# A change to a kernel

A Trainium2 kernel in Tile. Each change is traced through the code before it is run; then its result is given, and at the end why.

## The inputs

From the reference program:

~~~python
kernel_name = 'mk_xattn_ffn_d2_seqx_r4_4ac187'
~~~

The reference program's inputs, by name, type and shape:

~~~text
x: float32 [4, 1024, 256]
ctx_1024: float32 [4, 64, 256]
L0_xattn_conv_w: float32 [4, 256, 256]
L0_xattn_conv_b: float32 [256]
L0_ffn_routing_W: float32 [8, 256]
L0_ffn_expert_bias: float32 [8]
L0_ffn_sW1: float32 [256, 128]
L0_ffn_sb1: float32 [128]
L0_ffn_sW2: float32 [128, 256]
L0_ffn_sb2: float32 [256]
L0_ffn_rW1: float32 [8, 256, 128]
L0_ffn_rb1: float32 [8, 128]
L0_ffn_rW2: float32 [8, 128, 256]
L0_ffn_rb2: float32 [8, 256]
L1_xattn_Wq: float32 [256, 1024]
L1_xattn_bq: float32 [1024]
L1_xattn_Wk: float32 [256, 1024]
L1_xattn_bk: float32 [1024]
L1_xattn_Wv: float32 [256, 1024]
L1_xattn_bv: float32 [1024]
L1_xattn_Wo: float32 [1024, 256]
L1_xattn_bo: float32 [256]
L1_ffn_Wr: float32 [256, 8]
L1_ffn_W1: float32 [8, 256, 384]
L1_ffn_W2: float32 [8, 384, 256]
L1_ffn_W3: float32 [8, 256, 384]
~~~

## The kernel

This version passes the check below. Parts that the changes do not touch are left out, as marked.

~~~python
import math
from contextlib import ExitStack
import concourse.bass as bass
import concourse.tile as tile
from concourse import mybir
from concourse._compat import with_exitstack
from concourse.masks import make_identity
F32 = mybir.dt.float32
I32 = mybir.dt.int32
AF = mybir.ActivationFunctionType
ALU = mybir.AluOpType
AX = mybir.AxisListType
P = 128
B, T, D = 4, 1024, 256
NC = D // P
S = 64
GT = 4
GN = GT * P
E = 8
CONV = 512
RATE = 4
COMP = S // RATE
HEADS, HD = 16, 64
HP = HEADS // 2
HK = HEADS * S
HID = 384
NH = HID // P
# ... lines 28 to 39 stand in the diff
    for _ in main:
        next(side, None)
    for _ in side:
        pass
@with_exitstack
def kernel_body(
    ctx: ExitStack,
    tc: tile.TileContext,
    x: bass.AP,
    mem: bass.AP,
    conv_w: bass.AP,
    conv_b: bass.AP,
    routing_wT: bass.AP,
    expert_bias: bass.AP,
    sW1: bass.AP,
    sW2: bass.AP,
    rW1: bass.AP,
    rW2: bass.AP,
    b1T: bass.AP,
    sb2: bass.AP,
    rb2: bass.AP,
    WqT: bass.AP,
    bqT: bass.AP,
    Wk: bass.AP,
    bkT: bass.AP,
    Wv: bass.AP,
    bvT: bass.AP,
    Wo: bass.AP,
    bo: bass.AP,
    Wr: bass.AP,
    W1: bass.AP,
    W2: bass.AP,
    W3: bass.AP,
    out: bass.AP,
# ... lines 74 to 80 stand in the diff
    ps_o = ctx.enter_context(tc.tile_pool(name="ps_o", bufs=2, space=bass.MemoryType.PSUM))
    route = ctx.enter_context(tc.tile_pool(name="route", bufs=1))
    w0_stack = ctx.enter_context(ExitStack())
# ... lines 84 to 92 stand in the diff
    class Scratch:
        def __init__(self, b):
            self.b, self.at = b, 0
        def tile(self, shape, dtype, tag, name):
            dims = dict(zip("abc", shape[1:]))
            ap = spare(self.b, self.at, math.prod(dims.values()))[: shape[0]]
            self.at += math.prod(dims.values())
            return ap.rearrange(f"p ({' '.join(dims)}) -> p {' '.join(dims)}", **dims)
    def mm_tile(name):
# ... lines 102 to 108 stand in the diff
        xs = work0.tile([P, GT, D], F32, tag="xs", name=f"xs_{b}_{h}", bufs=3)
        lo, end = (COMP, CONV) if h == 0 else (CONV + S, T)
        full = (GT - 1) * P
        nc.sync.dma_start(xs[:, : GT - 1, :], x[b, lo : lo + full, :].rearrange("(j p) d -> p j d", p=P))
        nc.sync.dma_start(xs[: end - lo - full, GT - 1, :], x[b, lo + full : end, :])
        if h == 1:
            nc.sync.dma_start(xs[P - S :, GT - 1, :], mem[b])
        nc.sync.dma_start(xres[b][h], rows[b, h])
        xs_tiles[b, h] = xs
    l0_order = [(b, 1) for b in range(B)] + [(b, 0) for b in range(B)]
    for k in range(3):
        load_group(*l0_order[k])
    w1_0 = wpool.tile([P, E, NC, P], F32, tag="w1_0", name="w1_0")
    w2_0 = wpool.tile([P, E, D], F32, tag="w2_0", name="w2_0")
    b2_0 = wpool.tile([P, E, D], F32, tag="b2_0", name="b2_0")
    sw1 = work0.tile([P, NC, P], F32, tag="sw1", name="sw1", bufs=1)
# ... lines 125 to 128 left out
    rw_0 = work0.tile([P, NC, E], F32, tag="rw_0", name="rw_0", bufs=1)
# ... lines 130 to 135 left out
    nc.scalar.dma_start(sb2_r, sb2.unsqueeze(0))
# ... lines 137 to 140 left out
    half_c = const.tile([P, 2 * B * GT * 2], F32, tag="half_c", name="half_c")
    nc.gpsimd.memset(half_c, 0.5)
    before = const.tile([P, E, E], F32, tag="before", name="before")
# ... lines 144 to 146 left out
    wr_1 = const.tile([P, NC, E], F32, tag="wr_1", name="wr_1")
# ... lines 148 to 150 left out
    ones = const.tile([P, P], F32, tag="ones", name="ones")
    nc.gpsimd.memset(ones, 1.0)
    tri = const.tile([P, P], F32, tag="tri", name="tri")
    nc.gpsimd.memset(tri, 1.0)
    nc.gpsimd.affine_select(
        out=tri, in_=tri, compare_op=ALU.is_gt, fill=0.0, base=0, pattern=[[1, P]], channel_multiplier=-1
    )
    cap_c = const.tile([P, GT, E], F32, tag="cap_c", name="cap_c")
    for e in range(E):
        nc.gpsimd.memset(cap_c[:, :, e : e + 1], float(e * CAP))
    tile_i = const.tile([P, TILES], I32, tag="tile_i", name="tile_i")
    nc.gpsimd.iota(tile_i, [[1, TILES]], base=0, channel_multiplier=0)
    tile_n = const.tile([P, TILES], F32, tag="tile_n", name="tile_n")
    nc.gpsimd.tensor_copy(tile_n, tile_i)
    row_i = const.tile([P, 1], I32, tag="row_i", name="row_i")
    nc.gpsimd.iota(row_i, [[0, 1]], base=0, channel_multiplier=1)
    row_n = const.tile([P, 1], F32, tag="row_n", name="row_n")
    nc.gpsimd.tensor_copy(row_n, row_i)
    token_i = const.tile([P, 2 * B, GT], I32, tag="token_i", name="token_i")
    nc.gpsimd.iota(token_i.rearrange("p g j -> p (g j)"), [[P, 2 * B * GT]], base=0, channel_multiplier=1)
    last_rstd = []
    def ln_begin(src, parts, name):
# ... lines 173 to 176 left out
        n = len(parts)
        if min(parts) < P:
            nc.vector.memset(mv, 0.0)
        for j, p in enumerate(parts):
# ... lines 181 to 185 left out
    def ln_end(dst, src, parts, name, state, on_act=False):
        mv, rstd = state
        n = len(parts)
        if on_act:
            shift = small.tile([P, GT], F32, tag="shift", name=f"shift_{name}", bufs=4)
            nc.vector.scalar_tensor_tensor(shift[:, :n], mv[:, :n, 0], -1.0, rstd[:, :n], ALU.mult, ALU.mult)
            for j, p in enumerate(parts):
                nc.scalar.activation(
                    dst[:p, j, :], src[:p, j, :], AF.Identity, bias=shift[:p, j : j + 1], scale=rstd[:p, j : j + 1]
                )
            return
        for j, p in enumerate(parts):
            nc.vector.tensor_scalar(
                dst[:p, j, :], src[:p, j, :], mv[:p, j, 0:1], rstd[:p, j : j + 1], ALU.subtract, ALU.mult
# ... lines 200 to 207 stand in the diff
                nc.tensor.transpose(tr[:, j * P : (j + 1) * P], xn[:, j, c * P : (c + 1) * P], ident)
            nc.scalar.copy(xnT[:, c, :], tr)
        return xnT
    def gate_logits(xnT, w, name):
        ps = mm_tile(f"gl_{name}")
        for j in range(GT):
            for c in range(NC):
                nc.tensor.matmul(
                    ps[:, j * E : (j + 1) * E],
                    xnT[:, c, j * P : (j + 1) * P],
                    w[:, c, :],
                    start=(c == 0),
                    stop=(c == NC - 1),
                )
        return ps[:, : GT * E].rearrange("p (j e) -> p j e", e=E)
    def top2(a, name, each):
# ... lines 224 to 226 left out
        aj = a.unsqueeze(2).to_broadcast([P, GT, E, E])
        ae = a.unsqueeze(3).to_broadcast([P, GT, E, E])
        nc.vector.tensor_tensor(gt, aj, ae, ALU.is_gt)
        nc.vector.tensor_tensor(eq, aj, ae, ALU.is_equal)
        nc.vector.tensor_tensor(eq, eq, before.unsqueeze(1).to_broadcast([P, GT, E, E]), ALU.mult)
        nc.vector.tensor_tensor(gt, gt, eq, ALU.add)
        nc.vector.tensor_reduce(sel, gt, AX.X, ALU.add)
        for k in range(2):
# ... lines 235 to 242 stand in the diff
            self.n, self.pool = n, pool
            self.extra = EXTRA[n]
            self.xsorted = tc.dram_tile([ROWS, D + self.extra], F32, name=f"xsorted{n}")
            if self.extra:
                self.pos = self.keep([P, TILES], "pos")
            self.zero = self.keep([P, D + self.extra], "zero") if zero is None else zero
            nc.gpsimd.memset(self.zero, 0.0)
            self.pads = self.zero[:, D:]
            if not self.extra:
                self.ysorted = tc.dram_tile([TILES * P, D], F32, name=f"ysorted{n}")
                self.yrow = self.keep([P, 2 * B, GT, 2], "yrow", I32)
            self.choice = self.keep([P, 2 * B, GT, 2, E], "choice")
            self.row_of = self.keep([P, 2 * B, GT, 2], "row_of")
            self.logit = self.keep([P, 2 * B, GT, 2], "logit")
# ... lines 257 to 269 stand in the diff
        def keep(self, shape, name, dtype=F32):
# ... lines 271 to 277 stand in the diff
        yield
        cum = small.tile([P, GT, E], F32, tag="cum", name=f"cum_{name}")
        total = layer.keep([P, E], f"taken_{g}_")
        taken = layer.taken[-1]
        nc.vector.tensor_copy(cum[:, 0, :], taken)
        for j in range(GT):
            nc.vector.tensor_tensor(cum[:, j + 1, :] if j < GT - 1 else total, cum[:, j, :], sel[:, j, :], ALU.add)
        layer.taken.append(total)
        l2 = small.tile([P, GT, 2, E], F32, tag="l2", name=f"l2_{name}", bufs=1)
        nc.vector.tensor_tensor(l2, each, lg.unsqueeze(2).to_broadcast([P, GT, 2, E]), ALU.mult)
        nc.vector.tensor_reduce(layer.logit[:, g], l2, AX.X, ALU.add)
        ps = o_tile(f"rank_{name}")[:, : GT * E]
        nc.tensor.matmul(ps, tri, sel.rearrange("p j e -> p (j e)"), start=True, stop=False)
        nc.tensor.matmul(ps, ones, cum.rearrange("p j e -> p (j e)"), start=False, stop=True)
        yield
        place = small.tile([P, GT, E], F32, tag="place", name=f"place_{name}")
        nc.vector.tensor_tensor(place, ps.rearrange("p (j e) -> p j e", e=E), cap_c, ALU.add)
        mine = small.tile([P, GT, 2, E], F32, tag="mine", name=f"mine_{name}", bufs=1)
        nc.vector.tensor_tensor(mine, each, place.unsqueeze(2).to_broadcast([P, GT, 2, E]), ALU.mult)
        nc.vector.tensor_reduce(layer.row_of[:, g], mine, AX.X, ALU.add)
        slot = small.tile([P, GT, 2], I32, tag="slot", name=f"slot_{name}", bufs=3)
        nc.vector.tensor_copy(slot, layer.row_of[:, g])
        yield
        for j in range(GT):
            with tc.issue_after(last_rstd[-1].ins):
                for k in range(2):
                    dma = nc.gpsimd.indirect_dma_start(
                        out=layer.xsorted,
                        out_offset=bass.IndirectOffsetOnAxis(ap=slot[:, j, k : k + 1], axis=0),
# ... lines 307 to 313 stand in the diff
        for k in range(2):
            y = pool.tile([P, D], F32, tag="yk", name=f"yk{layer.n}_{g}{j}{k}", bufs=6)
            with tc.issue_after(last_rstd[-1].ins):
                nc.gpsimd.indirect_dma_start(
                    out=y,
                    out_offset=None,
                    in_=layer.ysorted,
                    in_offset=bass.IndirectOffsetOnAxis(ap=layer.yrow[:, g, j, k : k + 1], axis=0),
                )
# ... lines 323 to 329 stand in the diff
        for c in range(NC):
            nc.sync.dma_start(w1_0[:, :, c, :], rW1[:, c * P : (c + 1) * P, :].rearrange("e p f -> p e f"))
        tr = o_tile("b1r")[:E, :P]
        nc.tensor.transpose(tr, b1_c[:, :E], ident)
        b1r = spare(1, E * P, P)[:E]
        nc.scalar.copy(b1r, tr)
        yield
        nc.sync.dma_start(w2_0, rW2.rearrange("e p d -> p e d"))
        nc.sync.dma_start(b2_0, rb2.partition_broadcast(P))
        with tc.issue_after(last_rstd[-1].ins):
            for c in range(NC):
                nc.gpsimd.tensor_tensor(w1_0[:, :, c, :], w1_0[:, :, c, :], lastrow, ALU.subtract)
            nc.gpsimd.dma_start(w1_0[P - 1 :, :, NC - 1, :], b1r)
    def l0_memory(i):
        b, h = l0_order[i]
        xs = xs_tiles[b, h]
        parts = [P] * (GT - 1) + [P - COMP if h == 0 else P - S]
        state = ln_begin(xs, parts, f"m{i}")
        yield
        ln_end(xs, xs, parts, f"m{i}", state, on_act=True)
    def l0_norm(i):
        b, h = l0_order[i]
        xg, xs = xres[b][h], xs_tiles.pop((b, h))
        nc.vector.tensor_tensor(xg, xg, xs, ALU.add)
        xn = work0.tile([P, GT, D], F32, tag="xn", name=f"xn_a{i}", bufs=3)
        state = ln_begin(xg, [P] * GT, f"a{i}")
        yield
        ln_end(xn, xg, [P] * GT, f"a{i}", state, on_act=True)
        ready[0, i] = (xn, transposed(xn, f"a{i}", work0))
    def l0_logits(i):
        xn, xnT = ready.pop((0, i))
        gl = gate_logits(xnT, rw_0, f"a{i}")
        nc.gpsimd.memset(xn[:, :, D - 1 :], 1.0)
        ps = mm_tile(f"h_a{i}")
        for c in range(NC):
            nc.tensor.matmul(ps, sw1[:, c, :], xnT[:, c, :], start=(c == 0), stop=(c == NC - 1))
        sig = work0.tile([P, GN], F32, tag="sig", name=f"sig_a{i}")
        nc.scalar.activation(sig, ps, AF.Sigmoid, bias=sb1_c)
        ready[0, i] = (xn, gl, ps, sig)
    def l0_route(i):
        b, h = l0_order[i]
        xn, gl, ps, sig = ready.pop((0, i))
        lg = small.tile([P, GT, E], F32, tag="lg", name=f"lg_a{i}")
        nc.vector.tensor_tensor(lg, gl, eb_0.unsqueeze(1).to_broadcast([P, GT, E]), ALU.add)
        hT = work0.tile([P, GN], F32, tag="hT", name=f"hT_a{i}")
        nc.vector.scalar_tensor_tensor(hT, ps, sb1_c, sig, ALU.add, ALU.mult)
        ready[0, i] = hT
        yield
        yield from route_group(layer0, 2 * b + h, lg, xn, f"a{i}")
    def l0_shared(i):
        b, h = l0_order[i]
        xg, hT = xres[b][h], ready.pop((0, i))
        sums = []
        for j in range(0, GT, 2):
            po = mm_tile(f"y_a{i}_{j}")
            for k in range(2):
# ... lines 386 to 388 left out
                nc.tensor.matmul(y, ones[:1, :], sb2_r, start=False, stop=True)
            sums.append((po, xg[:, j : j + 2, :].rearrange("p j d -> p (j d)")))
        for po, both in sums:
            yield
            nc.vector.tensor_tensor(both, po, both, ALU.add)
# ... lines 394 to 411 left out
    def load_values(tab, i, n, top, engines):
        _, vals = nc.values_load_multi_w_load_instructions(
            tab[:, i : i + n], engines=engines, min_val=0, max_val=top, skip_runtime_bounds_check_because=WHY
        )
        return {i + k: v for k, v in enumerate(vals)}
    PE, DVE, SP = mybir.EngineType.PE, mybir.EngineType.DVE, mybir.EngineType.SP
    def l0_tiles(pool, table):
        first, offset = table
        step = 8
        rows, offs = {}, {}
# ... lines 422 to 425 left out
        def fetch(q):
# ... lines 427 to 431 left out
            xt = pool.tile([P, 2, D], F32, tag="xt", name=f"xt0_{q}", bufs=5)
# ... lines 433 to 435 left out
        def turn(q, xt):
            n = len(pairs[q])
            tr = mm_tile(f"xtr0_{q}")
            for k in range(n):
                for c in range(NC):
                    at = (k * NC + c) * P
# ... lines 442 to 445 left out
        def up(q, xT):
            n = len(pairs[q])
            ps = mm_tile(f"h0_{q}")[:, : n * P]
            for k, i in enumerate(pairs[q]):
                for c in range(NC):
                    w = w1[:, bass.ds(offs[i] + c * P, P)]
                    nc.tensor.matmul(
                        ps[:, k * P : (k + 1) * P], xT[:, k, c, :], w, start=(c == 0), stop=(c == NC - 1)
                    )
            sig = pool.tile([P, 2 * P], F32, tag="usig", name=f"usig0_{q}")
            u = pool.tile([P, 2 * P], F32, tag="u", name=f"u0_{q}")
            nc.scalar.activation(sig[:, : n * P], ps, AF.Sigmoid)
            nc.vector.tensor_tensor(u[:, : n * P], ps, sig[:, : n * P], ALU.mult)
# ... lines 459 to 467 left out
        def out_(q, uT):
# ... lines 469 to 471 left out
            for k, i in enumerate(pairs[q]):
                nc.tensor.matmul(
                    po[:, k * D : (k + 1) * D],
                    uT[:, k * P : (k + 1) * P],
                    w2[:, bass.ds(offs[i], D)],
# ... lines 477 to 479 left out
            for k, i in enumerate(pairs[q]):
                nc.vector.tensor_tensor(y[:, k, :], po[:, k * D : (k + 1) * D], b2[:, bass.ds(offs[i], D)], ALU.add)
            at = pairs[q][0] * P
            dst = layer0.ysorted[at : at + n * P, :].rearrange("(k p) d -> p k d", p=P)
            nc.sync.dma_start(dst, y[:, :n, :])
        ahead, last = 4, len(pairs)
        xts = {q: fetch(q) for q in range(ahead)}
        xTs = {q: turn(q, xts.pop(q)) for q in range(2)}
        uTs = {}
        for q in range(last + 1):
            if q + ahead < last:
                xts[q + ahead] = fetch(q + ahead)
# ... lines 492 to 499 left out
    def project(ctxT, w, bT, dst, name):
        for pr in range(HP):
            ps = mm_tile(f"{name}_{pr}")[:, :D]
            for c in range(NC):
                nc.tensor.matmul(
                    ps, w[:, c, pr * P : (pr + 1) * P], ctxT[:, c, :], start=(c == 0), stop=(c == NC - 1)
                )
            nc.scalar.activation(dst[:, pr, :], ps, AF.Identity, bias=bT[:, pr : pr + 1])
            yield
    def setup_keys(pool, ctxT, wk, wq, biases):
        kT = pool.tile([P, HP, B * S], F32, tag="kvT", name="kT")
        yield from project(ctxT, wk, biases[:, 1, :], kT, "k")
        last = pool.tile([P, HP, 1], F32, tag="last", name="last")
        nc.vector.tensor_copy(last, wq[:, :, D - 1 :])
        nc.vector.tensor_tensor(
            wq[:, :, : D - 1], wq[:, :, : D - 1], last.to_broadcast([P, HP, D - 1]), ALU.subtract
        )
        nc.vector.tensor_copy(wq[:, :, D - 1 :], biases[:, 0, :].unsqueeze(2))
        slots = big.rearrange("p (b n) -> p b n", b=B)
        for pr in range(0, HP, 2):
            for part in range(NC):
                off = OFF_M + part * HK
                for hh in range(2):
                    at = slice(hh * HD, (hh + 1) * HD)
                    ps = mm_tile(f"m_{pr}_{part}_{hh}")
                    for g in range(2):
                        w = wq[at, pr + g, part * P : (part + 1) * P]
                        nc.tensor.matmul(
                            ps[:, g * B * S : (g + 1) * B * S], w, kT[at, pr + g, :], start=True, stop=True
                        )
                    src = ps.rearrange("p (g b s) -> p g b s", g=2, b=B)
                    heads = slots[:, :, off + pr * P : off + (pr + 2) * P]
                    dst = heads.rearrange("p b (g h s) -> p g h b s", g=2, h=2)[:, :, hh]
                    nc.scalar.mul(dst, src, HD**-0.5)
                yield
    def setup_values(pool, ctxT, wv, wo, biases):
        vT = pool.tile([P, HP, B * S], F32, tag="kvT", name="vT")
        yield from project(ctxT, wv, biases[:, 2, :], vT, "v")
        for b in range(B):
            if b == 0:
                yield "v"
            for pr in range(0, HP, 2):
                for hh in range(2):
                    at = slice(hh * HD, (hh + 1) * HD)
                    ps = mm_tile(f"vo_{b}_{pr}_{hh}")
                    for g in range(2):
                        nc.tensor.matmul(
                            ps[at, g * D : (g + 1) * D],
                            vT[at, pr + g, b * S : (b + 1) * S],
                            wo[at, pr + g, :],
# ... lines 550 to 552 left out
                    dst = att(b, OFF_VO + pr * D, 2 * D, at)
                    if pr + hh == 0:
                        nc.vector.tensor_tensor(dst[:, :D], ps[at, :D], bo_bc[at, :], ALU.add)
                        nc.vector.tensor_copy(dst[:, D:], ps[at, D:])
                    else:
                        nc.scalar.copy(dst, ps[at, :])
                yield
# ... lines 560 to 566 stand in the diff
        ready[1, b, h] = transposed(xn, name, pool)
    def at_scores(pool, b, h, j):
        name = f"{b}{h}{j}"
        xnT = ready[1, b, h]
        L = pool.tile([P, HEADS, S], F32, tag="L", name=f"L_{name}", bufs=5)
        mx = small.tile([P, HEADS], F32, tag="mx", name=f"mx_{name}", bufs=4)
        sm = small.tile([P, HEADS], F32, tag="sm", name=f"sm_{name}", bufs=4)
        for half in range(2):
            ps = mm_tile(f"lg_{name}_{half}")
            for c in range(NC):
                m = att(b, OFF_M + c * HK + half * GN, GN)
                nc.tensor.matmul(
                    ps, xnT[:, c, j * P : (j + 1) * P], m, start=(c == 0), stop=(c == NC - 1)
                )
            heads = range(half * HP, (half + 1) * HP)
            nc.vector.tensor_reduce(
                mx[:, half * HP : (half + 1) * HP],
                ps.rearrange("p (g s) -> p g s", s=S),
# ... lines 585 to 588 left out
            for i, g in enumerate(heads):
                nc.scalar.activation(
                    L[:, g, :],
                    ps[:, i * S : (i + 1) * S],
# ... lines 593 to 597 left out
    def at_normalise(L, sm):
        nc.vector.reciprocal(sm, sm)
        nc.vector.tensor_tensor(L, L, sm.unsqueeze(2).to_broadcast([P, HEADS, S]), ALU.mult)
    def at_turn(pool, b, h, j, L):
        name = f"{b}{h}{j}"
        pT = pool.tile([P, HP, P], F32, tag="pT", name=f"pT_{name}")
        for half in range(2):
            tr = mm_tile(f"pt_{name}_{half}")
# ... lines 606 to 610 left out
    def at_out(b, h, j, pT):
        xg = xres[b][h]
        po = o_tile(f"ao_{b}{h}{j}")
        for pr in range(HP):
            nc.tensor.matmul(
                po,
                pT[:, pr, :],
                att(b, OFF_VO + pr * D, D),
                start=(pr == 0),
                stop=(pr == HP - 1),
            )
        nc.vector.tensor_tensor(xg[:, j, :], po, xg[:, j, :], ALU.add)
    def load_experts(n):
# ... lines 624 to 630 stand in the diff
            nc.sync.dma_start(part(OFF_W2, NH, D), W2[e].rearrange("(k p) d -> p k d", p=P))
    def l1_route(pool, b, h):
        name = f"c{b}{h}"
        xg = xres[b][h]
        g = 2 * b + h
        xn = pool.tile([P, GT, D + layer1.extra], F32, tag="xnr", name=f"xnr_{name}")
# ... lines 637 to 643 stand in the diff
        yield
        scatter = route_group(layer1, g, lg, xn, name)
        for _ in range(3):
            next(scatter)
        ex, lk = xn[:, :, D:], layer1.logit[:, g]
        w = small.tile([P, GT, 2], F32, tag="w", name=f"w_{name}")
        nc.vector.tensor_copy(ex[:, :, 0].bitcast(I32), token_i[:, g])
        nc.vector.tensor_copy(ex[:, :, 1], layer1.row_of[:, g, :, 0])
        nc.vector.tensor_tensor(w[:, :, 1], lk[:, :, 1], lk[:, :, 0], ALU.subtract)
        nc.scalar.activation(w[:, :, 1], w[:, :, 1], AF.Exp)
        nc.vector.tensor_scalar(w[:, :, 0], w[:, :, 1], 1.0, None, ALU.add)
        nc.vector.reciprocal(w[:, :, 0], w[:, :, 0])
# ... lines 656 to 679 stand in the diff
        upto = pool.tile([P, E, E], F32, tag="upto", name="upto")
# ... lines 681 to 710 stand in the diff
        shift = pool.tile([P, E], F32, tag="shift", name="shift")
        nc.vector.scalar_tensor_tensor(shift, begins, float(P), cap_c[:, 0, :], ALU.mult, ALU.subtract)
        k = 2 * B * GT * 2
        moved = pool.tile([P, k, E], F32, tag="moved", name="moved")
        at = pool.tile([P, k], F32, tag="at", name="at")
        nc.vector.tensor_tensor(
            moved,
            layer.choice.rearrange("p g j k e -> p (g j k) e"),
            shift.unsqueeze(1).to_broadcast([P, k, E]),
            ALU.mult,
        )
        nc.vector.tensor_reduce(at, moved, AX.X, ALU.add)
# ... lines 723 to 730 stand in the diff
            if i % step == 0:
                n = min(step, TILES - i)
# ... lines 733 to 739 stand in the diff
            tr = mm_tile(f"xtr_{i}")[:, :D]
            for c in range(NC):
                nc.tensor.transpose(tr[:, c * P : (c + 1) * P], xt[:, c * P : (c + 1) * P], ident)
            xT = pool.tile([P, NC, P], F32, tag="xT", name=f"xT_{i}", bufs=3)
            nc.scalar.copy(xT.rearrange("p c t -> p (c t)"), tr)
            return xT
        def up(i, xT):
# ... lines 747 to 755 stand in the diff
            nc.vector.tensor_tensor(u, u, ps_g, ALU.mult)
            return u
        def down(i, u):
            tr = mm_tile(f"utr_{i}")[:, :HID]
            for k in range(NH):
                nc.tensor.transpose(tr[:, k * P : (k + 1) * P], u[:, k * P : (k + 1) * P], ident)
# ... lines 762 to 764 left out
        def out_(i, uT):
            po = o_tile(f"yo_{i}")
            ex = exs.pop(i)
            wt = small.tile([P, 2], F32, tag="wt", name=f"wt_{i}", bufs=3)
            nc.vector.scalar_tensor_tensor(
                wt[:, :1], ex[:, 1:2], layer1.pos[:, i : i + 1], ex[:, 3:4], ALU.is_equal, ALU.mult
# ... lines 771 to 777 stand in the diff
            nc.gpsimd.indirect_dma_start(
                out=acc,
                out_offset=bass.IndirectOffsetOnAxis(ap=ex[:, :1].bitcast(I32), axis=0),
                in_=y,
                in_offset=None,
                compute_op=ALU.add,
            )
        ahead = 4
        xts = {i: fetch(i) for i in range(ahead)}
        xTs = {i: turn(i, xts.pop(i)) for i in range(2)}
        us, uTs = {}, {}
        for i in range(TILES + 1):
            if i + ahead < TILES:
# ... lines 791 to 796 stand in the diff
                xTs[i + 2] = turn(i + 2, xts.pop(i + 2))
            if i < TILES:
                uTs[i] = down(i, us.pop(i))
    ready = {}
    order = [(b, h) for b in range(B) for h in range(2)]
    setup_stack = ctx.enter_context(ExitStack())
    sp = setup_stack.enter_context(tc.tile_pool(name="setup", bufs=1, side="right"))
    def kv_weight(w, name):
        t = spare(B - 1, 0, NC * HK).rearrange("p (c f) -> p c f", c=NC)
        nc.sync.dma_start(t, w.rearrange("(c p) f -> p c f", p=P))
        return t
    def qo_weight(w, name):
        t = sp.tile([P, HP, D], F32, tag="wqo", name=name)
        nc.sync.dma_start(t, w.rearrange("(g p) d -> p g d", p=P))
        return t
    def setup():
        biases = sp.tile([P, 3, HP], F32, tag="biases", name="biases")
# ... lines 814 to 818 left out
        yield
        ctxT = sp.tile([P, NC, B * S], F32, tag="ctxT", name="ctxT")
        for c in range(NC):
# ... lines 822 to 825 left out
        yield
        yield from setup_keys(sp, ctxT, wk, wq, biases)
        wv, wo = kv_weight(Wv, "wv"), qo_weight(Wo, "wo")
        yield
        yield from setup_values(sp, ctxT, wv, wo, biases)
    also, held = setup(), []
    old = spare(2, 0, 2 * D).rearrange("p (k d) -> p k d", k=2)
    for b in range(B):
        nc.gpsimd.dma_start(old[(b % 2) * S : (b % 2 + 1) * S, b // 2, :], x[b, CONV : CONV + S, :])
    cw = spare(0, 0, RATE * NC * D).rearrange("p (r c o) -> p r c o", r=RATE, c=NC)
    nc.gpsimd.dma_start(cw, conv_w.rearrange("r (c p) o -> p r c o", p=P))
    cb = spare(2, 5 * D, D)[: B * COMP]
    nc.gpsimd.dma_start(cb, conv_b.partition_broadcast(B * COMP))
    comp = spare(2, 4 * D, D)[: B * COMP]
    def compress():
        layernorm(old, old, [P] * 2, "old")
        yield
        oldT = spare(2, 2 * D, 2 * D).rearrange("p (c t) -> p c t", c=NC)
        for c in range(NC):
# ... lines 845 to 849 left out
        steps = [(c, r) for c in range(NC) for r in range(RATE)]
        for c, r in steps:
            nc.tensor.matmul(
                po[: B * COMP, :],
# ... lines 854 to 858 left out
        yield
        nc.vector.tensor_tensor(comp, po[: B * COMP, :], cb, ALU.add)
    def step(gen):
        return next(gen, None)
    def fill(n):
        for _ in range(n):
            if not held:
                held.extend(k for k in [next(also)] if k)
    conv, experts = compress(), expert_weights()
    groups = len(l0_order)
    with tc.manual_schedule(engines={mybir.EngineType.DVE, mybir.EngineType.PE}):
        mem0, mem1, norm0 = l0_memory(0), l0_memory(1), l0_norm(0)
        for gen in (mem0, mem1, mem0, norm0, mem1, norm0, conv):
            step(gen)
        l0_logits(0)
        for i in range(groups):
            norm = l0_norm(i + 1) if i + 1 < groups else iter(())
            memory = l0_memory(i + 2) if i + 2 < groups else iter(())
            route_i = l0_route(i)
            if i == 1:
                step(conv)
            step(norm)
            if i + 3 < groups:
# ... lines 882 to 886 left out
            step(route_i)
            shared = l0_shared(i)
            step(shared)
            step(route_i)
            fill(0 if i == 0 else 2)
            step(norm)
            step(memory)
            step(route_i)
            step(shared)
            if i + 1 < groups:
                l0_logits(i + 1)
            if 0 < i < 3:
                step(experts)
            if i == 3:
                layer0.zero_spare()
            if i == 0:
                step(conv)
            step(route_i)
            step(memory)
            step(shared)
            if i > 0:
                for _ in behind:
                    pass
            behind = route_i
        for _ in behind:
            pass
# ... lines 913 to 915 left out
    with tc.tile_pool(name="tiles0", bufs=2) as lp:
        table = tile_table(layer0, Scratch(0))
        ends = next(table)
        for _ in table:
            pass
        l0_tiles(lp, ends)
        for _ in also:
            pass
        l0_weights()
# ... lines 925 to 936 stand in the diff
        lag = 2
        def feed(g):
            b, h = order[g]
            for half in range(2):
                for j in range(2):
                    combine(layer0, 2 * b + h, 2 * half + j, ap)
                yield
            yield from at_prep(ap, b, h)
        feeds = [feed(g) for g in range(groups)]
        routes = [l1_route(ap, b, h) for b, h in order]
        def go(gens, g):
            if 0 <= g < groups:
                next(gens[g], None)
        with tc.manual_schedule(engines={mybir.EngineType.PE, mybir.EngineType.Activation}):
            for _ in feeds[0]:
                pass
            go(feeds, 1)
            pending = []
            for t in range(len(tiles) + lag):
                g, s = divmod(t, GT)
                if t >= lag:
                    b, h, j, L, _ = pending.pop(0)
# ... lines 959 to 961 left out
                if s == 0:
                    go(routes, g - 2)
# ... lines 964 to 970 left out
                if s == 0:
                    go(feeds, g + 1)
                    go(routes, g - 2)
                elif s == 1:
                    go(feeds, g + 1)
                    for _ in range(2):
                        go(routes, g - 2)
                elif s == 2:
                    go(routes, g - 1)
                    for _ in range(2):
                        go(routes, g - 2)
                else:
# ... lines 983 to 994 stand in the diff
        nc.sync.dma_start(rows[at], acc[at, :])
def kernel(**inputs):
    import numpy as _np
    import concourse.bacc as _bacc
    from concourse.bass_utils import run_bass_kernel_spmd as _run
    a = {k: _np.asarray(v) for k, v in inputs.items()}
# ... lines 1001 to 1037 left out
    args.append(nc.dram_tensor("out_0_dram", (B, T, D), F32, kind="ExternalOutput").ap())
# ... lines 1039 to 1042 left out
~~~

## The check

Each version is built for the chip and then run in the instruction-level simulator with its race detector on. The run must end, and the outputs must be finite and agree with the reference within bounds. A version can fail by a data race, a semaphore race, a deadlock, NaN or inf, wrong values, a read of memory that it has not written, or a refusal by the build. The simulator fills memory that was never written with NaN and refuses most reads of bytes that still belong to an earlier tile. Tile gives a tile its slot at its first write; tiles of one tag take their slots in the order in which the code first writes them, while other ready work may be reordered; a deadlock over slots is found when the kernel is built. The race detector takes semaphore waits and drains, with what follows from them, as order. Queue order serves between TensorE's matmuls and transposes, except in the row-tile case below; on another engine it does not order a compute instruction's write after an earlier compute instruction's read, whatever the distance. It also counts as data races, when nothing orders them, two engines on one PSUM bank and 32-partition quadrant, reads included; two matmuls from different row tiles of one tiling mode into one bank and quadrant; and two Pool instructions in which different Q7 cores both read or both write the same 16 partitions, the cores being counted from each operand's start partition. A wait on an engine's compute instruction covers its earlier compute instructions. Most reads of SBUF or PSUM bytes last written under another tensor's name are refused, padding included.

## Change 1, to the kernel above

~~~diff
--- before.py
+++ after.py
@@ -28,12 +28,16 @@
 EPS = 1e-5
 OFF_M, OFF_VO = 0, NC * HK
 OFF_W3, OFF_W2, EXPERT = NC * HID, 2 * NC * HID, 2 * NC * HID + NH * D
+HEAD, HALF = 5, GT * D
 SLOT = max(OFF_VO + HP * D, 2 * EXPERT)
+SLOTS = HEAD * HALF + (B - 1) * SLOT
+TAIL = SLOTS + OFF_VO + HP * D
 WHY = "worked out from counts, which cannot leave these bounds"
 N = B * T
 CAP = N + P
 TILES = (2 * N + E * (P - 1)) // P
 SPARE = TILES - 2 * N // P
+EARLY, SEEN = 16, 5
 ROWS = E * CAP + SPARE * P
 EXTRA = (0, 4)
 def interleave(main, side):
@@ -74,7 +78,6 @@
 ):
     nc = tc.nc
     const = ctx.enter_context(tc.tile_pool(name="const", bufs=1))
-    xpool = ctx.enter_context(tc.tile_pool(name="xres", bufs=1))
     bigpool = ctx.enter_context(tc.tile_pool(name="big", bufs=1))
     small = ctx.enter_context(tc.tile_pool(name="small", bufs=2))
     ps_mm = ctx.enter_context(tc.tile_pool(name="ps_mm", bufs=6, space=bass.MemoryType.PSUM))
@@ -84,9 +87,9 @@
     wpool = w0_stack.enter_context(tc.tile_pool(name="w0", bufs=1))
     a_stack = w0_stack.enter_context(ExitStack())
     work0 = a_stack.enter_context(tc.tile_pool(name="work0", bufs=2))
-    big = bigpool.tile([P, B * SLOT], F32, tag="big", name="big")
+    big = bigpool.tile([P, TAIL + (2 * B - HEAD) * HALF], F32, tag="big", name="big")
     def att(b, lo, n, parts=slice(None)):
-        at = b * SLOT + lo
+        at = HEAD * HALF + b * SLOT + lo
         return big[parts, at : at + n]
     def spare(b, lo, n):
         return att(b, OFF_VO + lo, n)
@@ -102,7 +105,10 @@
         return ps_mm.tile([P, GN], F32, tag="mm", name=name)
     def o_tile(name):
         return ps_o.tile([P, D], F32, tag="o", name=name)
-    xres = [[xpool.tile([P, GT, D], F32, tag=f"x{b}{h}", name=f"x_{b}_{h}") for h in range(2)] for b in range(B)]
+    def half_batch(g):
+        at = g * HALF if g < HEAD else TAIL + (g - HEAD) * HALF
+        return big[:, at : at + HALF].rearrange("p (j d) -> p j d", d=D)
+    xres = [[half_batch(2 * b + h) for h in range(2)] for b in range(B)]
     rows = x.rearrange("b (h j p) d -> b h p j d", h=2, p=P)
     xs_tiles = {}
     def load_group(b, h):
@@ -200,8 +206,8 @@
             )
     def layernorm(dst, src, parts, name):
         ln_end(dst, src, parts, name, ln_begin(src, parts, name))
-    def transposed(xn, name, pool, tag="xnT"):
-        xnT = pool.tile([P, NC, GN], F32, tag=tag, name=f"xnT_{name}")
+    def transposed(xn, name, pool, tag="xnT", bufs=None):
+        xnT = pool.tile([P, NC, GN], F32, tag=tag, name=f"xnT_{name}", bufs=bufs)
         for c in range(NC):
             tr = mm_tile(f"tr_{name}_{c}")
             for j in range(GT):
@@ -235,8 +241,10 @@
             nc.vector.tensor_scalar(each[:, :, k, :], sel, float(k), None, ALU.is_equal)
         nc.vector.tensor_scalar(sel, sel, 2.0, None, ALU.is_lt)
         return sel
-    def unordered(inst, group):
+    def unordered(inst, group, other=None):
         tc.declare_no_dep(inst.ins, group=group, reason="disjoint rows")
+        if other:
+            tc.declare_no_dep(inst.ins, group=other, reason="disjoint rows")
         tc.add_to_no_dep_group(group, inst.ins)
     class Layer:
         def __init__(self, n, offsets, pool, zero=None):
@@ -257,13 +265,15 @@
             if n == 0:
                 self.weight = self.keep([P, 2 * B, GT, 2], "weight")
             self.first, self.offset = self.keep([1, TILES], "first", I32), self.keep([1, TILES], "offset", I32)
+            self.done = None
             self.behind = self.keep([1, E], "behind", I32)
             self.taken = [self.keep([P, E], "taken")]
             nc.gpsimd.memset(self.taken[0], 0.0)
-            self.last_off = sum(offsets)
+            self.last_off, self.base = max(offsets), offsets[0]
             self.off_c = self.keep([1, E], "off_c")
             for e in range(E):
-                nc.gpsimd.memset(self.off_c[:, e : e + 1], float((offsets + [0])[e]))
+                step = offsets[e + 1] - offsets[e] if e < E - 1 else 0
+                nc.gpsimd.memset(self.off_c[:, e : e + 1], float(step))
         def zero_spare(self):
             for k in range(SPARE):
                 self.zero_rows(E * CAP + k * P)
@@ -271,7 +281,7 @@
             return self.pool.tile(shape, dtype, tag=f"{name}{self.n}", name=f"{name}{self.n}")
         def zero_rows(self, at):
             rows = self.xsorted[at : at + P, :] if isinstance(at, int) else self.xsorted[bass.ds(at, P), :]
-            unordered(nc.sync.dma_start(rows, self.zero), f"scatter{self.n}")
+            unordered(nc.sync.dma_start(rows, self.zero), f"scatter{self.n}", f"fetch{self.n}")
     def route_group(layer, g, lg, xn, name):
         each = layer.choice[:, g]
         sel = top2(lg, name, each)
@@ -307,7 +317,7 @@
                         in_=xn[:, j, : D + layer.extra],
                         in_offset=None,
                     )
-                    unordered(dma, f"scatter{layer.n}")
+                    unordered(dma, f"scatter{layer.n}", f"fetch{layer.n}")
             yield
     def combine(layer, g, j, pool):
         xg = xres[g // 2][g % 2]
@@ -323,7 +333,7 @@
             nc.vector.scalar_tensor_tensor(
                 xg[:, j, :], y, layer.weight[:, g, j, k : k + 1], xg[:, j, :], ALU.mult, ALU.add
             )
-    layer0 = Layer(0, [NC * P] * (E - 1), route, spare(2, 6 * D, D + EXTRA[0]))
+    layer0 = Layer(0, [e * NC * P for e in range(E)], route, spare(2, 6 * D, D + EXTRA[0]))
     def expert_weights():
         lastrow = spare(1, 0, E * P).rearrange("p (e f) -> p e f", e=E)
         nc.sync.dma_start(lastrow, rW1[:, D - 1, :].partition_broadcast(P))
@@ -560,7 +570,7 @@
     def at_prep(pool, b, h):
         name = f"b{b}{h}"
         xg = xres[b][h]
-        xn = pool.tile([P, GT, D], F32, tag="xn", name=f"xn_{name}")
+        xn = pool.tile([P, GT, D], F32, tag="xn", name=f"xn_{name}", bufs=1)
         layernorm(xn, xg, [P] * GT, name)
         nc.vector.memset(xn[:, :, D - 1 :], 1.0)
         yield
@@ -624,7 +634,7 @@
         for i in range(2):
             e = 2 * n + i
             def part(lo, k, f):
-                at = n * SLOT + i * EXPERT + lo
+                at = places[n] + i * EXPERT + lo
                 return big[:, at : at + k * f].rearrange("p (c f) -> p c f", f=f)
             nc.sync.dma_start(part(0, NC, HID), W1[e].rearrange("(c p) f -> p c f", p=P))
             nc.sync.dma_start(part(OFF_W3, NC, HID), W3[e].rearrange("(c p) f -> p c f", p=P))
@@ -637,7 +647,7 @@
         layernorm(xn[:, :, :D], xg, [P] * GT, name)
         nc.sync.dma_start(acc[g * GN : (g + 1) * GN, :].rearrange("(j p) d -> p j d", p=P), xg)
         yield
-        xnT = transposed(xn, name, pool, "xnrT")
+        xnT = transposed(xn, name, pool, "xnrT", 1)
         yield
         lg = small.tile([P, GT, E], F32, tag="lg", name=f"lg_{name}")
         nc.vector.tensor_copy(lg, gate_logits(xnT, wr_1, name))
@@ -656,24 +666,42 @@
         nc.vector.tensor_tensor(ex[:, :, 2], w[:, :, 1], w[:, :, 0], ALU.mult)
         nc.vector.tensor_tensor(ex[:, :, 3], w[:, :, 0], ex[:, :, 2], ALU.subtract)
         yield from scatter
-    def tile_table(layer, pool):
+    def tile_table(layer, pool, early=False):
+        lo, n = (0, EARLY) if early else (EARLY if layer.done is not None else 0, TILES)
+        n -= lo
         ps = o_tile("counts")[:, :E]
-        nc.tensor.matmul(ps, ones, layer.taken[-1], start=True, stop=True)
+        nc.tensor.matmul(ps, ones, layer.taken[SEEN] if early else layer.taken[-1], start=True, stop=True)
         count = pool.tile([P, E], F32, tag="count", name="count")
         nc.vector.tensor_copy(count, ps)
-        behind_f = pool.tile([1, E], F32, tag="behind_f", name="behind_f")
-        behind = layer.behind
-        nc.vector.tensor_tensor(behind_f, count[:1], cap_c[:1, 0, :], ALU.add)
-        nc.vector.tensor_copy(behind, behind_f)
-        for v in load_values(behind, 0, E, E * CAP - P, [SP]).values():
-            layer.zero_rows(v)
+        if not early:
+            behind_f = pool.tile([1, E], F32, tag="behind_f", name="behind_f")
+            behind = layer.behind
+            nc.vector.tensor_tensor(behind_f, count[:1], cap_c[:1, 0, :], ALU.add)
+            nc.vector.tensor_copy(behind, behind_f)
+            for v in load_values(behind, 0, E, E * CAP - P, [SP]).values():
+                layer.zero_rows(v)
         tiles_of = pool.tile([P, E], F32, tag="tiles_of", name="tiles_of")
         more = pool.tile([P, E, N // P], F32, tag="more", name="more")
-        starts = tile_n[:, : N // P].unsqueeze(1).to_broadcast([P, E, N // P])
+        if early:
+            starts = tile_n[:, 1 : N // P + 1].unsqueeze(1).to_broadcast([P, E, N // P])
+        else:
+            starts = tile_n[:, : N // P].unsqueeze(1).to_broadcast([P, E, N // P])
         nc.vector.scalar_tensor_tensor(
-            more, starts, float(P), count.unsqueeze(2).to_broadcast([P, E, N // P]), ALU.mult, ALU.is_lt
+            more,
+            starts,
+            float(P),
+            count.unsqueeze(2).to_broadcast([P, E, N // P]),
+            ALU.mult,
+            ALU.is_le if early else ALU.is_lt,
         )
         nc.vector.tensor_reduce(tiles_of, more, AX.X, ALU.add)
+        skip = pool.tile([P, E], F32, tag="skip", name="skip")
+        nc.vector.tensor_scalar(skip, tiles_of, -float(P), float(CAP), ALU.mult, ALU.add)
+        if not early and layer.done is not None:
+            nc.vector.tensor_tensor(tiles_of, tiles_of, layer.done, ALU.subtract)
+            nc.vector.scalar_tensor_tensor(
+                skip[:, : E - 1], layer.done[:, 1:], float(P), skip[:, : E - 1], ALU.mult, ALU.add
+            )
         begins = pool.tile([P, E], F32, tag="begins", name="begins")
         parts = P if layer.extra else 1
         ends = pool.tile([parts, E], F32, tag="ends", name="ends")
@@ -681,30 +709,34 @@
         nc.vector.tensor_tensor(upto, before, tiles_of.unsqueeze(1).to_broadcast([P, E, E]), ALU.mult)
         nc.vector.tensor_reduce(begins, upto, AX.X, ALU.add)
         nc.vector.tensor_tensor(ends, begins[:parts], tiles_of[:parts], ALU.add)
-        past = pool.tile([parts, TILES, E], F32, tag="past", name="past")
+        past = pool.tile([parts, n, E], F32, tag="past", name="past")
         nc.vector.tensor_tensor(
             past,
-            ends.unsqueeze(1).to_broadcast([parts, TILES, E]),
-            tile_n[:parts].unsqueeze(2).to_broadcast([parts, TILES, E]),
+            ends.unsqueeze(1).to_broadcast([parts, n, E]),
+            tile_n[:parts, :n].unsqueeze(2).to_broadcast([parts, n, E]),
             ALU.is_le,
         )
-        skip = pool.tile([parts, E], F32, tag="skip", name="skip")
-        nc.vector.tensor_scalar(skip, tiles_of[:parts], -float(P), float(CAP), ALU.mult, ALU.add)
-        prod = pool.tile([parts, TILES, E], F32, tag="prod", name="prod")
-        tab = pool.tile([parts, TILES], F32, tag="tab", name="tab")
-        first, offset = layer.first, layer.offset
-        nc.vector.tensor_tensor(prod, past, skip.unsqueeze(1).to_broadcast([parts, TILES, E]), ALU.mult)
+        prod = pool.tile([parts, n, E], F32, tag="prod", name="prod")
+        tab = pool.tile([parts, n], F32, tag="tab", name="tab")
+        first, offset = layer.first[:, lo : lo + n], layer.offset[:, lo : lo + n]
+        nc.vector.tensor_tensor(prod, past, skip[:parts].unsqueeze(1).to_broadcast([parts, n, E]), ALU.mult)
         nc.vector.tensor_reduce(tab, prod, AX.X, ALU.add)
-        nc.vector.scalar_tensor_tensor(tab, tile_n[:parts], float(P), tab, ALU.mult, ALU.add)
+        nc.vector.scalar_tensor_tensor(tab, tile_n[:parts, :n], float(P), tab, ALU.mult, ALU.add)
+        if not early and layer.done is not None:
+            nc.vector.scalar_tensor_tensor(
+                tab, layer.done[:, :1].to_broadcast([P, n]), float(P), tab, ALU.mult, ALU.add
+            )
         nc.vector.tensor_copy(first, tab[:1])
-        off = pool.tile([1, TILES], F32, tag="off", name="off")
-        nc.vector.tensor_tensor(
-            prod[:1], past[:1], layer.off_c.unsqueeze(1).to_broadcast([1, TILES, E]), ALU.mult
-        )
+        off = pool.tile([1, n], F32, tag="off", name="off")
+        nc.vector.tensor_tensor(prod[:1], past[:1], layer.off_c.unsqueeze(1).to_broadcast([1, n, E]), ALU.mult)
         nc.vector.tensor_reduce(off, prod[:1], AX.X, ALU.add)
-        nc.vector.tensor_copy(offset, off)
+        nc.vector.tensor_scalar(offset, off, float(layer.base), None, ALU.add)
         if layer.extra:
-            nc.vector.tensor_scalar(layer.pos, tab, row_n, None, ALU.add)
+            nc.vector.tensor_scalar(layer.pos[:, lo : lo + n], tab, row_n, None, ALU.add)
+        if early:
+            layer.done = layer.keep([P, E], "done")
+            nc.vector.tensor_scalar(begins, begins, -1.0, float(EARLY), ALU.mult, ALU.add)
+            nc.vector.scalar_tensor_tensor(layer.done, begins, 0.0, tiles_of, ALU.max, ALU.min)
         yield first, offset
         if layer.extra:
             return
@@ -723,8 +755,9 @@
         nc.vector.tensor_tensor(
             layer.yrow.rearrange("p g j k -> p (g j k)"), at, layer.row_of.rearrange("p g j k -> p (g j k)"), ALU.add
         )
-    def l1_tiles(pool, table):
-        first, offset = table
+    def l1_tiles(pool, between):
+        first, offset = layer1.first, layer1.offset
+        weights = big[:, :SLOTS]
         step = 8
         rows, offs, exs = {}, {}, {}
         def fetch(i):
@@ -733,7 +766,9 @@
                 rows.update(load_values(first, i, n, ROWS - P, [SP]))
                 offs.update(load_values(offset, i, n, layer1.last_off, [PE]))
             xt = pool.tile([P, D + layer1.extra], F32, tag="xt", name=f"xt_{i}", bufs=8)
-            nc.sync.dma_start(xt, layer1.xsorted[bass.ds(rows[i], P), :])
+            dma = nc.sync.dma_start(xt, layer1.xsorted[bass.ds(rows[i], P), :])
+            if i < EARLY:
+                tc.add_to_no_dep_group("fetch1", dma.ins)
             return xt
         def turn(i, xt):
             exs[i] = xt[:, D:]
@@ -747,9 +782,9 @@
             ps_h, ps_g = mm_tile(f"h_{i}")[:, :HID], mm_tile(f"g_{i}")[:, :HID]
             for ps, lo in ((ps_h, 0), (ps_g, OFF_W3)):
                 for c in range(NC):
-                    w = big[:, bass.ds(offs[i] + lo + c * HID, HID)]
+                    w = weights[:, bass.ds(offs[i] + lo + c * HID, HID)]
                     nc.tensor.matmul(ps, xT[:, c, :], w, start=(c == 0), stop=(c == NC - 1))
-            sig = pool.tile([P, HID], F32, tag="usig", name=f"usig_{i}")
+            sig = pool.tile([P, HID], F32, tag="usig", name=f"usig_{i}", bufs=1)
             u = pool.tile([P, HID], F32, tag="u", name=f"u_{i}")
             nc.scalar.activation(sig, ps_h, AF.Sigmoid)
             nc.vector.tensor_tensor(u, ps_h, sig, ALU.mult)
@@ -771,7 +806,7 @@
             )
             nc.vector.tensor_tensor(wt[:, 1:], wt[:, :1], ex[:, 2:3], ALU.add)
             for k in range(NH):
-                w = big[:, bass.ds(offs[i] + OFF_W2 + k * D, D)]
+                w = weights[:, bass.ds(offs[i] + OFF_W2 + k * D, D)]
                 nc.tensor.matmul(po, uT[:, k, :], w, start=(k == 0), stop=(k == NH - 1))
             y = pool.tile([P, D], F32, tag="y", name=f"y_{i}", bufs=4)
             nc.vector.tensor_scalar(y, po, wt[:, 1:], None, ALU.mult)
@@ -791,6 +826,7 @@
                 xts[i + ahead] = fetch(i + ahead)
             if i < TILES:
                 us[i] = up(i, xTs.pop(i))
+            next(between, None)
             if i > 0:
                 out_(i - 1, uTs.pop(i - 1))
             if i + 2 < TILES:
@@ -925,12 +961,14 @@
     w0_stack.close()
     setup_stack.close()
     route1 = ctx.enter_context(tc.tile_pool(name="route1", bufs=1))
-    layer1 = Layer(1, [EXPERT + (SLOT - 2 * EXPERT if e % 2 else 0) for e in range(E - 1)], route1)
+    places = [HEAD * HALF + n * SLOT for n in range(B - 1)] + [0]
+    layer1 = Layer(1, [places[e // 2] + e % 2 * EXPERT for e in range(E)], route1)
     acc = tc.dram_tile([N + P, D], F32, name="acc")
     nc.gpsimd.iota(layer1.pads[:, :1].bitcast(I32), [[0, 1]], base=N, channel_multiplier=1)
     nc.gpsimd.memset(layer1.pads[:, 1:2], -1.0)
     layer1.zero_spare()
     tp = ctx.enter_context(tc.tile_pool(name="table", bufs=1, side="right"))
+    lp = ctx.enter_context(tc.tile_pool(name="l1", bufs=2, side="right"))
     with tc.tile_pool(name="att", bufs=2) as ap:
         tiles = [(b, h, j) for b, h in order for j in range(GT)]
         groups = len(order)
@@ -983,12 +1021,23 @@
                     go(feeds, g + 2)
                 if s == 2 and g % 2 == 0 and 0 < g < groups:
                     load_experts(g // 2 - 1)
-            load_experts(B - 1)
-            for g in range(groups):
-                for _ in routes[g]:
+                if (g, s) == (groups - 1, 0):
+                    load_experts(B - 1)
+                if (g, s) == (SEEN + 2, 2):
+                    for _ in tile_table(layer1, tp, early=True):
+                        pass
+            for _ in routes[-2]:
+                pass
+            def rest():
+                for _ in range(4):
+                    yield next(routes[-1])
+                for _ in routes[-1]:
                     pass
-    with tc.tile_pool(name="l1", bufs=2) as lp:
-        l1_tiles(lp, next(tile_table(layer1, tp)))
+                yield
+                for _ in tile_table(layer1, tp):
+                    pass
+            next(routes[-1])
+            l1_tiles(lp, rest())
     rows = out.rearrange("b t d -> (b t) d")
     for g in range(2 * B):
         at = slice(g * GN, (g + 1) * GN)
~~~

### Trace

1. The diff, hunk by hunk.
- Constants: HEAD=5, HALF=1024, SLOTS, TAIL, EARLY=16, SEEN=5.
- `xpool` goes; `big` widens; `att` gains a base of HEAD*HALF; `xres` becomes views of `big`.
- `transposed` gains `bufs`; `unordered` gains a second group; `zero_rows` and the scatters name `fetch{n}`.
- Layer: `done`, `base`, and `off_c` as differences.
- `xn` and `xnrT` get one buffer.
- `load_experts` uses `places`.
- `tile_table` gains an early form.
- `l1_tiles` takes `between`, reads `weights`, groups its early fetches, and gives `usig` one buffer.
- `lp` opens beside `att`; the ending interleaves the last route with the expert tiles.

2. Layout numbers. NC=2, HK=1024, so OFF_VO=2048. HP*D=2048, EXPERT=1536+768=2304, SLOT=max(4096, 4608)=4608. SLOTS=5120+3*4608=18944, TAIL=18944+4096=23040. Width of `big` is 23040+3*1024=26112 floats. Halves 0 to 4 lie at 0..5120 and halves 5 to 7 at 23040..26112. Slot b lies at 5120+4608b, so slot 3 covers 18944..23040. The areas are disjoint, and `spare(B - 1, 0, NC * HK)` ends exactly at 23040.

3. Expert places: [5120, 9728, 14336, 0]. Could `load_experts(3)` overwrite live halves? It writes 0..4608 at (7,0). The last residual read of half 4 is the `acc` DMA in the first step of routes[4], at g=5, s=2. The last write of half 4 is the `at_out` of t=19, at t=21, which is g=5, s=1. Both come earlier in the code, so Tile orders them by region.

4. Offsets. Layer 1 base is 5120; the steps are 2304 within and between the first three slots, and -16640 from expert 5 to expert 6. The partial sums give 5120, 7424, ..., 16640, 0, 2304. The maximum plus EXPERT is 18944=SLOTS, so `weights` is not overrun. Layer 0 has base 0 and maximum 1792, the same as its old sum.

5. Early table. taken[5] is the total after groups 0..4, which is 5120 entries. Full tiles number at least (5120-8*127)/128, above 32, so 16 exist. `done` is min(max(16-begins, 0), tiles_of). The late form gives row e*CAP+P*(done[e]+i-begins[e]) once the `skip` correction and `done[:, :1]` are added. The two forms together cover each tile once. Spare tiles number 71 less the ceilings' sum, at most 7=SPARE. This closes.

6. Are the early fetches left unordered against groups 0..4? The fetch only joins `fetch1`; the scatters declare the missing dependency. The printed calls keep declaring and joining separate, which suggests that the fetch keeps its wait on earlier scatters. Later scatters and zero rows touch ranks at or after taken[5], so their rows are disjoint from the 16 full tiles. The builder's semantics are not printed.

7. Do routes 0..5 still finish without the old drain? A route yields three times, then once per j, so seven advances issue everything. It gets one at (r+1, 2), two at (r+2, 0), two at s=1 and two at s=2: seven. routes[6] is drained explicitly. routes[7] gets one advance, four in `rest`, then a drain at i=4; the late table comes at i=5. Tiles 16 and up are loaded at i=12, after it.

8. Buffers. `xt` lives from its fetch until `out_`, from i-1 to i+4, six of eight. `usig` is consumed within `up`. `xnrT` is read one step after it is written. Part of the feed loop is left out, so the `xn` order cannot be fully checked. The space total includes omitted tags and cannot be formed.

9. The moved base demands a look at every user of `big` that does not go through `att`. One is in `setup_keys`: `slots = big.rearrange("p (b n) -> p b n", b=B)`, then `heads = slots[:, :, off + pr * P : off + (pr + 2) * P]`. No hunk touches it. Before the change, `big` had B*SLOT=18432 columns, so n=4608 and slot b began at b*4608, agreeing with `att`. Now n=26112/4=6528, which divides evenly, so the rearrange is accepted.

10. Where do these writes land? `off` is 0 or 1024 and `pr` runs 0, 2, 4, 6, so each b receives columns 0..2048 of its stripe: b=0 at 0..2048, b=1 at 6528..8576, b=2 at 13056..15104, b=3 at 19584..21632. The first of these overwrites residual halves 0 and 1, which still serve layer 0's result. The values there are finite, so that is only corruption.

11. What does the reader take? `m = att(b, OFF_M + c * HK + half * GN, GN)`. For b=0, c=0, half=0 this is 5120..5632. Who writes those columns? Half 4 ends at 5120. The stripe of b=0 ends at 2048 and that of b=1 starts at 6528. `spare` and `Scratch(0)` start at 5120+2048=7168. Scratch(0) grows upward from there: its printed tiles sum to about 2230 floats, staying above 7168. `load_experts(0)` does write 5120 onward, but only at g=2, s=2, after batch 0's scores.

12. So columns 5120..6528 of `big` have no writer before batch 0's first score matmul. The first trip, (b,h,j)=(0,0,0), half 0, c=0, uses 512 columns that are all unwritten. Tile sees no such gap at the tile level, since `big` as a whole has writers, and no schedule can fill it.

13. Weighing. The tables, the early fetches and the expert places hold by arithmetic. The stale `slots` view is certain on every schedule: it puts the score matrices in the wrong columns, and `at_scores` reads bytes that were never written. Overwritten residuals (wrong values) precede it in time but do not stop the run. The forecast is a read of never-written memory, with NaN as the nearest alternative label.

Verdict before the run: it reads memory that it has not written, or goes out of bounds (chance of passing: 4 in 100).

### Result

The version read memory that it had not written, or went out of bounds.

~~~text
RuntimeError: Attempt to read data for sbuf tensor big_79 (id: 6) accessed memory that's uninitialized
~~~

## Trying a fix

Steps 9 to 12 found this fault. The message names `big_79`, the tensor `big`, as uninitialized; the unwritten columns 5120 to 6528 fit that. The `slots` view must regain `att`'s base `HEAD * HALF` and stride `SLOT`; moving the readers instead would break the new layout.

~~~diff
--- before.py
+++ after.py
@@ -526,5 +526,5 @@
         )
         nc.vector.tensor_copy(wq[:, :, D - 1 :], biases[:, 0, :].unsqueeze(2))
-        slots = big.rearrange("p (b n) -> p b n", b=B)
+        slots = big[:, HEAD * HALF : HEAD * HALF + B * SLOT].rearrange("p (b n) -> p b n", b=B)
         for pr in range(0, HP, 2):
             for part in range(NC):
~~~

The view now starts at 5120 with stride 4608, so batch b's scores land at 5120+4608b, where `att` reads them. Its nominal end, 23552, passes TAIL by 512 columns, but only the first 2048 of each stripe are written, so half 5 is untouched. No space is added. Remaining risks are the new fetch ordering, the left-out feed lines and the space of `lp` beside `att`; the build and start of the run already got past placement. Chance of passing: 80 in 100.

The patched version passed the check.

The run confirms the base and stride of `slots`, and with them the change's layout; the patched version was not run on a chip. The patch cures the fault: it adds no ordering and no space and gives up nothing of the change. Writing through `att` per batch, where `heads` is formed, would serve as well. Fetch ordering and space, named as risks in the forecast, brought no refusal.

## Why change 1 failed

The check refuses a matmul's read of bytes that were never written. An offset helper and a view over one buffer agree only while both use the same base and stride. Before the change, `att` began at column 0 and `big` held exactly `B * SLOT` columns, so dividing it by B gave the stride SLOT.

By the code a chip would be harmed too (not run): scores would use whatever the unwritten columns held, and residual halves 0 and 1 would be overwritten.

The trace in hindsight. Steps 9 to 12 decided it. Recounted, the expert bases up to 16640, the 5120 entries after five groups, the seven route advances and the 2230 floats of Scratch(0) agree with the printed code.

Step 6 rested on a guess about the dependency groups, and step 8 left the `xn` order and the space total open. Since the patched version passes with only the `slots` line changed, the build and the simulator accept those parts. The overwritten residuals of step 10 are gone as well, since the writes of `setup_keys` now begin at 5120.

To carry over. When a change gives a shared buffer a new base or width, check each access to it that does not go through the offset helper, above all a view that divides the whole buffer. An evenly dividing `rearrange` still builds with the wrong stride.
